# GpSimd layer-norm statistics: scalar-constant instructions replaced by tensor-tensor instructions over constant tiles

A Trainium2 kernel in raw Bass, reviewed for correctness before it was run.

## The reference

~~~python
import numpy as np
import jax
import jax.numpy as jnp
def _softmax(x, axis=-1):
    return jax.nn.softmax(x, axis=axis)
def _gelu(x):
    return jax.nn.gelu(x, approximate=True)
def _silu(x):
    return jax.nn.silu(x)
def _sigmoid(x):
    return jax.nn.sigmoid(x)
def _layernorm(x, axis=-1, eps=1e-05):
    m = jnp.mean(x, axis=axis, keepdims=True)
    v = jnp.var(x, axis=axis, keepdims=True)
    return (x - m) / jnp.sqrt(v + eps)
def _scatter_add(tgt, idx, src, axis=0):
    return tgt.at[idx].add(src)
def _segment_sum(src, seg, n):
    return jax.ops.segment_sum(src, seg, n)
kernel_name = 'mk_metaformer_d1_conv_nhwc128_r4_08de2f'
def setup_inputs(seed: int=0):
    np.random.seed(seed)
    _w = jnp.asarray
    def _rec_inputs():
        import jax
        import jax.numpy as jnp
        _gk = jax.random.key(seed)
        x = -0.0002091 + 1 * jax.random.normal(jax.random.fold_in(_gk, 1), (16, 56, 56, 32), jnp.float32)
        return x
    x = _rec_inputs()
    def _L0_conv_setup():
        import jax, jax.numpy as jnp
        import numpy as np
        WS, SHIFT, HEADS = (7, 3, 4)
        def _rel_index(ws):
            coords = np.stack(np.meshgrid(np.arange(ws), np.arange(ws), indexing='ij')).reshape(2, -1)
            rel = (coords[:, :, None] - coords[:, None, :]).transpose(1, 2, 0)
            rel[:, :, 0] += ws - 1
            rel[:, :, 1] += ws - 1
            rel[:, :, 0] *= 2 * ws - 1
            return rel.sum(-1)
        def _attn_mask(H, W, ws, shift):
            img = np.zeros((H, W))
            cnt = 0
            sl = (slice(0, -ws), slice(-ws, -shift), slice(-shift, None))
            for h in sl:
                for w in sl:
                    img[h, w] = cnt
                    cnt += 1
            mw = img.reshape(H // ws, ws, W // ws, ws).transpose(0, 2, 1, 3).reshape(-1, ws * ws)
            diff = mw[:, None, :] - mw[:, :, None]
            return np.where(diff != 0, -100.0, 0.0).astype(np.float32)
        key = jax.random.key(seed)
        ks = jax.random.split(key, 5)
        B, H, W, C = (16, 56, 56, 32)
        x = jax.random.normal(ks[0], (B, H, W, C), dtype=jnp.float32)
        w_qkv = jax.random.normal(ks[1], (C, 3 * C), dtype=jnp.float32) * 0.02
        b_qkv = jnp.zeros((3 * C,), dtype=jnp.float32)
        w_proj = jax.random.normal(ks[2], (C, C), dtype=jnp.float32) * 0.02
        b_proj = jnp.zeros((C,), dtype=jnp.float32)
        rel_table = jax.random.normal(ks[3], ((2 * WS - 1) ** 2, HEADS), dtype=jnp.float32) * 0.02
        return {'x': x, 'w_qkv': w_qkv, 'b_qkv': b_qkv, 'w_proj': w_proj, 'b_proj': b_proj, 'rel_table': rel_table}
    _L0_conv_all = _L0_conv_setup()
    _L0_conv_in = {k: v for k, v in _L0_conv_all.items() if k in ('w_qkv', 'b_qkv', 'w_proj', 'b_proj', 'rel_table')}
    del _L0_conv_all
    def _L0_ffn_setup():
        import jax, jax.numpy as jnp
        import numpy as np
        B, N, D, C, E, K = (8, 2048, 32, 32, 8, 2)
        key = jax.random.key(seed)
        k0, k1, k2 = jax.random.split(key, 3)
        x = jax.random.normal(k0, (B, N, D), dtype=jnp.float32)
        router_w = jax.random.normal(k1, (D, E), dtype=jnp.float32) * 0.05
        router_b = jnp.zeros((E,), dtype=jnp.float32)
        expert_w = jax.random.normal(k2, (E, D, C), dtype=jnp.float32) * (1.0 / np.sqrt(D))
        expert_b = jnp.zeros((E, C), dtype=jnp.float32)
        return {'x': x, 'router_w': router_w, 'router_b': router_b, 'expert_w': expert_w, 'expert_b': expert_b}
    _L0_ffn_all = _L0_ffn_setup()
    _L0_ffn_in = {k: v for k, v in _L0_ffn_all.items() if k in ('router_w', 'router_b', 'expert_w', 'expert_b')}
    del _L0_ffn_all
    return {'x': x, 'L0_conv_w_qkv': _L0_conv_in['w_qkv'], 'L0_conv_b_qkv': _L0_conv_in['b_qkv'], 'L0_conv_w_proj': _L0_conv_in['w_proj'], 'L0_conv_b_proj': _L0_conv_in['b_proj'], 'L0_conv_rel_table': _L0_conv_in['rel_table'], 'L0_ffn_router_w': _L0_ffn_in['router_w'], 'L0_ffn_router_b': _L0_ffn_in['router_b'], 'L0_ffn_expert_w': _L0_ffn_in['expert_w'], 'L0_ffn_expert_b': _L0_ffn_in['expert_b']}
def reference(x, L0_conv_w_qkv, L0_conv_b_qkv, L0_conv_w_proj, L0_conv_b_proj, L0_conv_rel_table, L0_ffn_router_w, L0_ffn_router_b, L0_ffn_expert_w, L0_ffn_expert_b):
    import jax
    import jax.numpy as jnp
    def _L0_conv_ref(x, w_qkv, b_qkv, w_proj, b_proj, rel_table):
        import jax, jax.numpy as jnp
        import numpy as np
        WS, SHIFT, HEADS = (7, 3, 4)
        def _rel_index(ws):
            coords = np.stack(np.meshgrid(np.arange(ws), np.arange(ws), indexing='ij')).reshape(2, -1)
            rel = (coords[:, :, None] - coords[:, None, :]).transpose(1, 2, 0)
            rel[:, :, 0] += ws - 1
            rel[:, :, 1] += ws - 1
            rel[:, :, 0] *= 2 * ws - 1
            return rel.sum(-1)
        def _attn_mask(H, W, ws, shift):
            img = np.zeros((H, W))
            cnt = 0
            sl = (slice(0, -ws), slice(-ws, -shift), slice(-shift, None))
            for h in sl:
                for w in sl:
                    img[h, w] = cnt
                    cnt += 1
            mw = img.reshape(H // ws, ws, W // ws, ws).transpose(0, 2, 1, 3).reshape(-1, ws * ws)
            diff = mw[:, None, :] - mw[:, :, None]
            return np.where(diff != 0, -100.0, 0.0).astype(np.float32)
        B, H, W, C = x.shape
        ws, shift, nh = (WS, SHIFT, HEADS)
        d = C // nh
        scale = d ** (-0.5)
        N = ws * ws
        mask = jnp.asarray(_attn_mask(H, W, ws, shift))
        rel_idx = _rel_index(ws).reshape(-1)
        xs = jnp.roll(x, (-shift, -shift), axis=(1, 2))
        xw = xs.reshape(B, H // ws, ws, W // ws, ws, C).transpose(0, 1, 3, 2, 4, 5).reshape(-1, N, C)
        Bn = xw.shape[0]
        qkv = (xw @ w_qkv + b_qkv).reshape(Bn, N, 3, nh, d).transpose(2, 0, 3, 1, 4)
        q, k, v = (qkv[0] * scale, qkv[1], qkv[2])
        attn = jax.nn.softmax(jnp.einsum('bhnd,bhmd->bhnm', q, k), axis=-1)
        bias = rel_table[rel_idx].reshape(N, N, nh).transpose(2, 0, 1)
        attn = attn + bias[None]
        nW = mask.shape[0]
        attn = (attn.reshape(Bn // nW, nW, nh, N, N) + mask[None, :, None]).reshape(Bn, nh, N, N)
        out = jnp.einsum('bhnm,bhmd->bhnd', attn, v).transpose(0, 2, 1, 3).reshape(Bn, N, C)
        out = out @ w_proj + b_proj
        out = out.reshape(B, H // ws, W // ws, ws, ws, C).transpose(0, 1, 3, 2, 4, 5).reshape(B, H, W, C)
        return jnp.roll(out, (shift, shift), axis=(1, 2))
    def _L0_ffn_ref(x, router_w, router_b, expert_w, expert_b):
        import jax, jax.numpy as jnp
        import numpy as np
        B, N, D, C, E, K = (8, 2048, 32, 32, 8, 2)
        router_probs = jax.nn.softmax(x @ router_w + router_b, axis=-1)
        top_p, top_i = jax.lax.top_k(router_probs, K)
        top_p = top_p / jnp.sum(top_p, axis=-1, keepdims=True)
        expert_out = jnp.einsum('bnd,edc->bnec', x, expert_w) + expert_b
        gathered = jnp.take_along_axis(expert_out, top_i[..., None], axis=2)
        return jnp.einsum('bnk,bnkc->bnc', top_p, gathered)
    def _gn(v, G=32, eps=1e-05):
        B_, H_, W_, C_ = v.shape
        g = v.reshape(B_, H_, W_, G, C_ // G)
        m = jnp.mean(g, axis=(1, 2, 4), keepdims=True)
        s = jnp.var(g, axis=(1, 2, 4), keepdims=True)
        return ((g - m) / jnp.sqrt(s + eps)).reshape(v.shape)
    def _ln_c(v, eps=1e-06):
        m = jnp.mean(v, axis=-1, keepdims=True)
        s = jnp.var(v, axis=-1, keepdims=True)
        return (v - m) / jnp.sqrt(s + eps)
    def _ln_t(v, eps=1e-05):
        m = jnp.mean(v, axis=-1, keepdims=True)
        s = jnp.var(v, axis=-1, keepdims=True)
        return (v - m) / jnp.sqrt(s + eps)
    def _to_tokens(v):
        B_, H_, W_, C_ = v.shape
        return v.reshape(B_, H_ * W_, C_)
    def _from_tokens(t, like):
        return t.reshape(like.shape)
    x = x + _L0_conv_ref(_ln_c(x), L0_conv_w_qkv, L0_conv_b_qkv, L0_conv_w_proj, L0_conv_b_proj, L0_conv_rel_table)
    t = _to_tokens(x)
    t = t + _L0_ffn_ref(_ln_t(t), L0_ffn_router_w, L0_ffn_router_b, L0_ffn_expert_w, L0_ffn_expert_b)
    x = _from_tokens(t, x)
    return x
_drawn_inputs = setup_inputs
def setup_inputs(seed=0):
    import zlib
    import numpy as np
    out = dict(_drawn_inputs(seed))
    spreads = {'L0_conv_b_qkv': (0.0, 0.1),
     'L0_conv_b_proj': (0.0, 0.716),
     'L0_ffn_router_b': (0.0, 0.44),
     'L0_ffn_expert_b': (0.0, 0.8)}
    factors = {'L0_conv_rel_table': 200.0}
    for name, (base, spread) in spreads.items():
        noise = np.random.default_rng([zlib.crc32(name.encode()), seed]).standard_normal(out[name].shape)
        drawn = base * np.exp(spread * noise) if base else spread * noise
        out[name] = jnp.asarray(drawn.astype(out[name].dtype))
    for name, factor in factors.items():
        out[name] = (out[name] * factor).astype(out[name].dtype)
    return out
~~~

## The kernel before

This version passed the check below.

Parts that the change does not touch are left out, as marked.

~~~python
from contextlib import ExitStack
import numpy as np
import concourse.bass as bass
from concourse import mybir
F32 = mybir.dt.float32
F32R = mybir.dt.float32r
BF16 = mybir.dt.bfloat16
ALU = mybir.AluOpType
ACT = mybir.ActivationFunctionType
AX = mybir.AxisListType.X
IMAGES, SIDE, C = 16, 56, 32
WS, SHIFT, HEADS = 7, 3, 4
D = C // HEADS
SCALE = float(D) ** -0.5
N = WS * WS
E = 8
UNITS = 16
ROWS = 2 * SIDE
A = 4
Q = 16
TOK = A * WS
COLS = Q * N
HALF = COLS // 2
EVEN = N + 1
PAD = 64
SLOT = 32
HN = HEADS * N
GROUPS = 4
LN1_EPS, LN2_EPS = 1e-6, 1e-5
BELOW_ALL = -3.0e38
ROW_CUTS = ((0, 48), (48, 53), (53, 56))
COL_CUTS = ((0, 25), (25, 28))
TRANSFERS = 2 * len(ROW_CUTS) * len(COL_CUTS)
PRE_FILLS = 12
TOKEN_FILLS = 5
WEIGHT_FILLS = 19
AHEAD = 6
MIX_PRODUCTS = (5, 9, 13, 16)
SHIFT_STEP = 2
TOP2_STEPS = 22
PROBS_STEP = 15
GAP_STEP = 9
NORM1 = ("load", "norm1_center", "norm1_square", "norm1_scale")
PRE_ORDER = ("keep", "xt", "xt", "prepare", "qk", "qk", "qk", "qk", "place", "v", "v", "ob", "ob", "obt", "obt")
LATE = ("replicate", "wt", "mix", "mix_drain", "final", "store")
SIDE_TASKS = {
# ... lines 47 to 60 left out
PROLOGUE = tuple((0, name) for name in NORM1 + ("keep",)) + ((1, "load"),) + tuple(
# ... lines 62 to 64 left out
TAIL = ((0, 6), (1, 2), (0, 2), (1, 2), (0, 3), (1, 1), (0, 3), (1, 1), (0, 3), (1, 1), (0, 7), (1, 12), (2, 24))
class Unit:
    def __init__(self, n, slab, par, number=None):
        self.n, self.slab, self.par = n, slab, par
        self.number = number
    def has_before(self, back):
        return self.number is None or self.number >= back
    def has_after(self):
        return self.number is None or self.number < UNITS - 1
    def after(self):
        return Unit(self.n + 1, None, None)
    def before(self, back):
        return Unit(self.n - back, None, None)
def fixed(n):
    return Unit(n, n // 2, n % 2, n)
def in_loop(it, offset):
    return Unit(it * 2 + offset, it + offset // 2, offset % 2)
def macro_step(older, post, att, ahead, next_unit):
    def side(place):
        for name, i in SIDE_TASKS.get(place, ()):
            unit = (next_unit if name in NORM1 else ahead if name in PRE_ORDER else
                    older if name in LATE else post)
            if unit is not None:
                yield name, unit, i
    for s in range(Q):
        yield "scores", att, s
        yield from side((s, 0))
        unit, q = (att, s + AHEAD) if s + AHEAD < Q else (ahead, s + AHEAD - Q)
        if unit is not None:
            yield "maximum", unit, q
            if q % 4 == 3:
                yield "split", unit, q // 4
        if s % 4 == 1:
            unit = att if s > 1 else post
            if unit is not None:
                yield "invert", unit, 2 * ((s // 4 - 1) % GROUPS) + 1
        yield from side((s, 1))
        yield "pv", att, s
        if s % 4 == SHIFT_STEP:
            g = (s // 4 + 1) % GROUPS
            if g or ahead is not None:
                yield "shift", att if g else ahead, g
        if s % 4 == 0:
            unit = att if s else post
            if unit is not None:
                yield "spread_sums", unit, (s // 4 - 1) % GROUPS
                yield "invert", unit, 2 * ((s // 4 - 1) % GROUPS)
# ... lines 112 to 114 left out
def program(eng):
    unit = [fixed(n) for n in range(UNITS)] + [None, None]
    seen = []
    for n, name in PROLOGUE:
# ... lines 119 to 123 left out
    yield "shift", unit[0], 0
    yield from macro_step(None, None, *unit[0:3])
    yield from macro_step(None, *unit[0:4])
    yield from macro_step(*unit[0:5])
    yield from macro_step(*unit[1:6])
# ... lines 129 to 146 left out
def shape_constants():
# ... lines 148 to 150 left out
    for kind in range(4):
        for g in range(2):
            region = late(ii) * (kind & 1) + 2 * late(jj) * ((kind >> 1) & g)
            mask[PAD * g:PAD * g + N, kind, :N] = np.where(region[:, None] != region[None, :], -100.0, 0.0)
    shift_sel = np.zeros((128, 4, 2, 2, PAD), np.float32)
    for part in range(2):
# ... lines 157 to 166 left out
    rank = np.tile(np.arange(E, 0, -1, dtype=np.float32), (128, 1))
# ... lines 168 to 172 left out
CONST_COLS = {"ident": 128, "mask": 4 * PAD, "rank": E}
CONST_BF16_COLS = {"identb": 128, "first3": 128, "shift_sel": 4 * 2 * 128, "weight_sel": E * 128}
WEIGHT_COLS = {"wq": 128, "wk": 128, "biases": 4, "wv": 4 * C, "w_proj_o": 2 * C, "w_proj_b": 4 * 128,
# ... lines 176 to 201 left out
        for b in range(2):
            for h in range(HEADS):
                w_proj_b[b, h % 2, a, :, b, h // 2, a, :] = w_proj[D * h:D * h + D]
    for g in range(2):
        for h in range(HEADS):
            w_proj_o[h, g, :, g, :] = w_proj[D * h:D * h + D]
    rows = lambda t, n: np.ascontiguousarray(t).reshape(n, -1)
    return side_by_side({
        "wq": rows(wq, 128), "wk": rows(wk, 128), "biases": rows(biases, 128), "wv": rows(wv, 128),
        "w_proj_o": rows(w_proj_o, 128), "w_proj_b": rows(w_proj_b, 128), "wr": rows(wr, 128),
        "rb": np.broadcast_to(router_b, (128, E)), "bv_raw": np.broadcast_to(b_qkv[2 * C:], (3, C)),
        "eb_raw": rows(eb_raw, 96), "we": rows(we, 128),
    }, WEIGHT_COLS)
def metaformer_block(nc, x, weights, rel_table, consts, consts_bf16, out):
    with ExitStack() as ctx:
        def sb(name, shape, dt=F32):
            return ctx.enter_context(nc.sbuf_tensor(name, shape, dt))
        def bank(name):
            return ctx.enter_context(nc.psum_tensor(name, [128, 512], F32))
        weight_tile = sb("weight_tile", [128, sum(WEIGHT_COLS.values())])
        const_tile = sb("const_tile", [128, sum(CONST_COLS.values())])
        const_bf16_tile = sb("const_bf16_tile", [128, sum(CONST_BF16_COLS.values())], BF16)
        part = {}
        for tile, cols in ((weight_tile, WEIGHT_COLS), (const_tile, CONST_COLS), (const_bf16_tile, CONST_BF16_COLS)):
            c0 = 0
            for name, n in cols.items():
                part[name] = tile[:, c0:c0 + n]
                c0 += n
        ident, identb, first3 = part["ident"], part["identb"], part["first3"]
        mask = part["mask"].rearrange("p (k n) -> p k n", k=4)
        rank = part["rank"][0:ROWS, :]
        shift_sel = part["shift_sel"].rearrange("p (q s m) -> p q s m", q=4, s=2)
        weight_sel = part["weight_sel"][0:96, :].rearrange("p (s a m) -> p s a m", s=2, a=A)
        wq, wk = part["wq"], part["wk"]
        wv = part["wv"].rearrange("p (g s c) -> p g s c", g=2, s=2)
        w_proj_o = part["w_proj_o"].rearrange("p (g c) -> p g c", g=2)
        w_proj_b = part["w_proj_b"].rearrange("p (b s a c) -> p b s a c", b=2, s=2, a=A)
        wr = part["wr"].rearrange("p (a e) -> p a e", a=A)
        we = part["we"].rearrange("p (s c) -> p s c", s=2)
        biases = part["biases"]
        rb = part["rb"][0:ROWS, :]
        eb_raw, bv_raw = part["eb_raw"][0:96, :], part["bv_raw"][0:3, :]
        rel_raw = sb("rel_raw", [128, WS, WS, HEADS])
        bt = sb("bt", [128, HEADS, 4, PAD])
        eb_rest = sb("eb_rest", [96, 128])
        eb = sb("eb", [96, 3, 128], BF16)
        bv_rest = sb("bv_rest", [3, C])
        bv_parts = sb("bv_parts", [3, 3, C], BF16)
        bv_rows = sb("bv_rows", [3, 2, C])
        bv = sb("bv", [128, Q, C], BF16)
        minus_half = sb("minus_half", [ROWS, TOK])
        xin = sb("xin", [ROWS, A, WS, C])
        x_kept = [sb(f"x_kept{i}", [ROWS, A, WS, C]) for i in range(2)]
        xc1 = sb("xc1", [ROWS, WS, A, C])
        sq = sb("sq", [ROWS, WS, A, C])
        st1 = sb("st1", [ROWS, 5, TOK])
        xt = sb("xt", [128, Q, WS, WS])
        qp, kp = sb("qp", [128, Q, N]), sb("kp", [128, Q, PAD])
        qbd = [sb(f"qbd{i}", [128, Q, HEADS, N]) for i in range(2)]
        kz = [sb(f"kz{i}", [128, Q, A, PAD]) for i in range(2)]
        vb = [sb(f"vb{i}", [128, Q, 2, HEADS, SLOT]) for i in range(2)]
        obs = sb("obs", [128, 8, 2, 2, 2, 16])
        obt = [sb(f"obt{i}", [128, 2, 8, N]) for i in range(2)]
        mx = [sb(f"mx{i}", [2 * N, 2, 4, A]) for i in range(2)]
        ms = [sb(f"ms{i}", [2 * N, 2, 2, 16], BF16) for i in range(2)]
        mr = [sb(f"mr{i}", [128, HN], BF16) for i in range(2)]
        pt = [sb(f"pt{i}", [128, 2, HEADS, N]) for i in range(2)]
        oe = [sb(f"oe{i}", [128, 4, 2, N]) for i in range(2)]
        rz = [sb(f"rz{i}", [128, 4, 2, N]) for i in range(2)]
        on = sb("on", [128, 2, Q, N])
        waited = sb("waited", [1, 1])
        ym = sb("ym", [128, WS, ROWS])
        x2 = [sb(f"x2_{i}", [ROWS, A, WS, C]) for i in range(2)]
        xc2 = sb("xc2", [ROWS, WS, A, C])
        st2 = sb("st2", [ROWS, 5, TOK])
        x2t = sb("x2t", [128, COLS])
        logits, pick1, pick2 = (sb(n, [ROWS, TOK, E]) for n in ("logits", "pick1", "pick2"))
        tmp, mixw, mix_rest = (sb(n, [ROWS, TOK, E]) for n in ("tmp", "mixw", "mix_rest"))
        top = sb("top", [ROWS, 8, TOK])
        w_parts = sb("w_parts", [ROWS, WS, 3, A * E], BF16)
        wt = sb("wt", [96, COLS], BF16)
        x4 = sb("x4", [128, A, COLS])
        zt = sb("zt", [128, A, HALF])
        ps_max, ps_scores, ps_pv = bank("ps_max"), bank("ps_scores"), bank("ps_pv")
        ps_pre, ps_acc = bank("ps_pre"), bank("ps_acc")
        ps_token, ps_weight = bank("ps_token"), [bank(f"ps_weight{i}") for i in range(2)]
        per_unit = {
            "x_loaded": 16 * TRANSFERS, "x_kept_ready": 16, "out_stored": 16 * TRANSFERS,
            "sum1": 1, "mean1": 1, "centered1": 1, "squared1": 1, "sqsum1": 1, "var1": 1,
            "rstd1": 1, "normed1": 1,
            "sum2": 1, "mean2": 1, "centered2": 1, "squared2": 1, "sqsum2": 1, "var2": 1,
            "rstd2": 1, "normed2": 1,
            "pre_filled": PRE_FILLS, "pre_drained": PRE_FILLS,
            "q_placed": 16 * A * HEADS, "k_placed": 16 * A,
            "max_filled": Q, "max_taken": Q, "shift_rounded": GROUPS, "shift_split": GROUPS,
            "shift_turned": GROUPS, "shift_rows_ready": GROUPS,
            "scores_filled": Q, "probs_ready": Q, "pv_done": Q, "pv_drained": GROUPS,
            "sums_spread": GROUPS, "sums_inverted": 2 * GROUPS, "o_normed": 2 * GROUPS,
            "projected": 2, "y_drained": 2, "sum_drained": 2,
            "token_filled": TOKEN_FILLS, "token_drained": TOKEN_FILLS,
            "weight_filled": WEIGHT_FILLS, "weight_drained": WEIGHT_FILLS,
            "top2_step": TOP2_STEPS, "gap_exp": 1, "x4_first": 16 * A, "x4_ready": 16 * 3, "mixed": 4,
        }
        def sem(name):
            return ctx.enter_context(nc.semaphore(name))
        x_loaded = sem("x_loaded")
        x_kept_ready = sem("x_kept_ready")
        out_stored = sem("out_stored")
        sum1 = sem("sum1")
        mean1 = sem("mean1")
        centered1 = sem("centered1")
        squared1 = sem("squared1")
        sqsum1 = sem("sqsum1")
        var1 = sem("var1")
        rstd1 = sem("rstd1")
        normed1 = sem("normed1")
        sum2 = sem("sum2")
        mean2 = sem("mean2")
        centered2 = sem("centered2")
        squared2 = sem("squared2")
        sqsum2 = sem("sqsum2")
        var2 = sem("var2")
        rstd2 = sem("rstd2")
        normed2 = sem("normed2")
        pre_filled = sem("pre_filled")
        pre_drained = sem("pre_drained")
        q_placed = sem("q_placed")
        k_placed = sem("k_placed")
        max_filled = sem("max_filled")
        max_taken = sem("max_taken")
        shift_rounded = sem("shift_rounded")
        shift_split = sem("shift_split")
        shift_turned = sem("shift_turned")
        shift_rows_ready = sem("shift_rows_ready")
        scores_filled = sem("scores_filled")
        probs_ready = sem("probs_ready")
        pv_done = sem("pv_done")
        pv_drained = sem("pv_drained")
        sums_spread = sem("sums_spread")
        sums_inverted = sem("sums_inverted")
        o_normed = sem("o_normed")
        projected = sem("projected")
        y_drained = sem("y_drained")
        sum_drained = sem("sum_drained")
        token_filled = sem("token_filled")
        token_drained = sem("token_drained")
        weight_filled = sem("weight_filled")
        weight_drained = sem("weight_drained")
        top2_step = sem("top2_step")
        gap_exp = sem("gap_exp")
        x4_first = sem("x4_first")
        x4_ready = sem("x4_ready")
        mixed = sem("mixed")
        zeroed = sem("zeroed")
        zeroed_even = sem("zeroed_even")
        zeroed_odd = sem("zeroed_odd")
        odd_v_zeroed = sem("odd_v_zeroed")
        consts_loaded = sem("consts_loaded")
        weights_loaded = sem("weights_loaded")
        rel_zeroed = sem("rel_zeroed")
        rel_loaded = sem("rel_loaded")
        weight_step = sem("weight_step")
        weights_ready = sem("weights_ready")
        def upto(name, unit, i=None):
            k = per_unit[name]
            return unit.n * k + (k if i is None else i + 1)
        def over(s, n):
            return s.unsqueeze(2).to_broadcast([s.shape[0], s.shape[1], n])
        def pieces(dram, tile, unit):
            view = tile.rearrange("p j k c -> p (j k) c")
            for b in range(2):
                for r0, r1 in ROW_CUTS:
                    for c0, c1 in COL_CUTS:
                        h = (r0 + SHIFT) % SIDE
                        w = (TOK * unit.par + c0 + SHIFT) % SIDE
                        yield (view[SIDE * b + r0:SIDE * b + r1, c0:c1, :],
                               dram[unit.slab * 2 + b, h:h + r1 - r0, w:w + c1 - c0, :])
# ... lines 379 to 395 left out
        def _(sp):
            def load(v, _):
                if v.has_before(1):
                    sp.wait_ge(centered1, upto("centered1", v.before(1)))
                    sp.wait_ge(x_kept_ready, upto("x_kept_ready", v.before(1)))
                for tile, dram in pieces(x, xin, v):
                    sp.dma_start(tile, dram).then_inc(x_loaded, 16)
            def keep(v, _):
                sp.wait_ge(x_loaded, upto("x_loaded", v))
# ... lines 405 to 408 left out
            def place(v, _):
                sp.wait_ge(pre_drained, upto("pre_drained", v, 5))
                if v.has_before(2):
                    sp.wait_ge(scores_filled, upto("scores_filled", v.before(2)))
                if v.number == 0:
                    sp.wait_ge(zeroed, 1)
                    sp.wait_ge(zeroed_even, 1)
                if v.number == 1:
                    sp.wait_ge(zeroed_odd, 1)
                for h in range(HEADS):
                    for a in range(A):
                        r = slice(C * a + D * h, C * a + D * h + D)
                        sp.dma_start(qbd[v.par][r, :, h, :], qp[r, :, :]).then_inc(q_placed, 16)
                for a in range(A):
                    r = slice(C * a, C * a + C)
                    sp.dma_start(kz[v.par][r, :, a, :], kp[r, :, :]).then_inc(k_placed, 16)
            def replicate(w, _):
                sp.wait_ge(token_drained, upto("token_drained", w, 3))
                if w.has_before(1):
                    sp.wait_ge(mixed, upto("mixed", w.before(1)))
                for a in range(A):
                    sp.dma_start(x4[0:C, a, :], x2t[C * a:C * a + C, :]).then_inc(x4_first, 16)
                sp.wait_ge(x4_first, upto("x4_first", w))
                for e in range(1, 4):
                    sp.dma_start(x4[C * e:C * e + C, :, :].rearrange("p a t -> p (a t)"),
                                 x4[0:C, :, :].rearrange("p a t -> p (a t)")).then_inc(x4_ready, 16)
            def store(w, _):
                sp.wait_ge(weight_drained, upto("weight_drained", w))
                for tile, dram in pieces(out, x2[w.par], w):
                    sp.dma_start(dram, tile).then_inc(out_stored, 16)
            for step, unit, i in program(sp):
                if step == "load":
                    load(unit, i)
                    if unit.number == 0:
                        sp.wait_ge(rel_zeroed, 1)
                        for dst, src in rel_list:
                            sp.dma_start(dst, src).then_inc(rel_loaded, 16)
                elif step == "keep":
                    keep(unit, i)
                elif step == "place":
                    place(unit, i)
                elif step == "replicate":
                    replicate(unit, i)
                elif step == "store":
                    store(unit, i)
            sp.wait_ge(out_stored, UNITS * per_unit["out_stored"])
        @block.gpsimd
        def _(pool):
            def norm1_center(v, _):
                pool.wait_ge(sum1, upto("sum1", v))
                nc.gpsimd.tensor_scalar(st1[:, 1, :], st1[:, 0, :], -1.0 / C, None, ALU.mult).then_inc(mean1, 1)
                pool.wait_ge(mean1, upto("mean1", v))
                if v.has_before(1):
                    pool.wait_ge(pre_filled, upto("pre_filled", v.before(1), 1))
                nc.gpsimd.tensor_tensor(
                    xc1[:, :, :, :], xin.rearrange("p j k c -> p k j c"),
                    st1[:, 1, :].rearrange("p (j k) -> p k j", j=A).unsqueeze(3).to_broadcast([ROWS, WS, A, C]),
                    ALU.add).then_inc(centered1, 1)
            def norm1_scale(v, _):
                pool.wait_ge(sqsum1, upto("sqsum1", v))
                nc.gpsimd.tensor_scalar(st1[:, 3, :], st1[:, 2, :], 1.0 / C, LN1_EPS, ALU.mult, ALU.add).then_inc(var1, 1)
                pool.wait_ge(var1, upto("var1", v))
                nc.gpsimd.tensor_tensor(st1[:, 4, :], st1[:, 3, :], minus_half[:, :], ALU.pow).then_inc(rstd1, 1)
                pool.wait_ge(rstd1, upto("rstd1", v))
                pool.wait_ge(squared1, upto("squared1", v))
                xc = xc1[:, :, :, :].rearrange("p k j c -> p (k j) c")
                nc.gpsimd.tensor_tensor(xc, xc, over(st1[:, 4, :], C), ALU.mult).then_inc(normed1, 1)
            def norm2_center(w, _):
                pool.wait_ge(sum2, upto("sum2", w))
                nc.gpsimd.tensor_scalar(st2[:, 1, :], st2[:, 0, :], -1.0 / C, None, ALU.mult).then_inc(mean2, 1)
                pool.wait_ge(mean2, upto("mean2", w))
                if w.has_before(1):
                    pool.wait_ge(token_filled, upto("token_filled", w.before(1), 3))
                nc.gpsimd.tensor_tensor(
                    xc2[:, :, :, :], x2[w.par].rearrange("p j k c -> p k j c"),
                    st2[:, 1, :].rearrange("p (j k) -> p k j", j=A).unsqueeze(3).to_broadcast([ROWS, WS, A, C]),
                    ALU.add).then_inc(centered2, 1)
            def norm2_scale(w, _):
                pool.wait_ge(sqsum2, upto("sqsum2", w))
                nc.gpsimd.tensor_scalar(st2[:, 3, :], st2[:, 2, :], 1.0 / C, LN2_EPS, ALU.mult, ALU.add).then_inc(var2, 1)
                pool.wait_ge(var2, upto("var2", w))
                nc.gpsimd.tensor_tensor(st2[:, 4, :], st2[:, 3, :], minus_half[:, :], ALU.pow).then_inc(rstd2, 1)
                pool.wait_ge(rstd2, upto("rstd2", w))
                pool.wait_ge(squared2, upto("squared2", w))
                xc = xc2[:, :, :, :].rearrange("p k j c -> p (k j) c")
                nc.gpsimd.tensor_tensor(xc, xc, over(st2[:, 4, :], C), ALU.mult).then_inc(normed2, 1)
            def invert(u, i):
                g, half = divmod(i, 2)
                quads = slice(2 * half, 2 * half + 2)
                pool.wait_ge(sums_inverted, upto("sums_inverted", u, i))
                if i == 0:
                    if u.has_before(1):
                        pool.wait_ge(projected, upto("projected", u.before(1), 1))
                nc.gpsimd.tensor_tensor(
                    on[:, :, 4 * g + 2 * half:4 * g + 2 * half + 2, :], oe[g % 2][:, quads, :, :].rearrange("p q s n -> p s q n"),
                    rz[g % 2][:, quads, :, :].rearrange("p q s n -> p s q n"), ALU.mult).then_inc(o_normed, 1)
            at = [0]
            def link(ins, w):
                ins.then_inc(top2_step, 1)
                pool.wait_ge(top2_step, upto("top2_step", w, at[0]))
                at[0] += 1
            def top2(w, i):
                tt = nc.gpsimd.tensor_tensor
                if i == 5:
                    at[0] = PROBS_STEP
                    pool.wait_ge(top2_step, upto("top2_step", w, PROBS_STEP - 1))
                    link(tt(pick1[:, :, :], pick1[:, :, :], over(top[:, 5, :], E), ALU.mult), w)
                    link(tt(pick2[:, :, :], pick2[:, :, :], over(top[:, 4, :], E), ALU.mult), w)
                    link(tt(mixw[:, :, :], pick1[:, :, :], pick2[:, :, :], ALU.add), w)
                    return
                parts = [w_parts[:, :, k, :] for k in range(3)]
                view = lambda t: t[:, :, :].rearrange("p (k j) e -> p k (j e)", j=A)
                whole, rest = view(mixw), view(mix_rest)
                if i == 6:
                    if w.has_before(1):
                        pool.wait_ge(weight_filled, upto("weight_filled", w.before(1), 0))
                    link(tt(parts[0], view(pick1), view(pick2), ALU.add), w)
                    link(tt(rest, whole, parts[0], ALU.subtract), w)
                else:
                    link(tt(parts[1], whole, parts[0], ALU.subtract), w)
                    link(tt(parts[2], rest, parts[1], ALU.subtract), w)
                    assert at[0] == TOP2_STEPS, at[0]
            nc.gpsimd.memset(minus_half[:, :], -0.5)
            nc.gpsimd.memset(qbd[0][:, :, :, :], 0.0)
            nc.gpsimd.memset(kz[0][:, :, :, :], 0.0).then_inc(zeroed_even, 1)
            for step, unit, i in program(pool):
                if step == "norm1_center":
                    norm1_center(unit, i)
                elif step == "norm1_scale":
                    norm1_scale(unit, i)
                elif step == "norm2_center":
                    norm2_center(unit, i)
                elif step == "norm2_scale":
                    norm2_scale(unit, i)
                elif step == "invert":
                    invert(unit, i)
                elif step == "top2" and i >= 5:
                    top2(unit, i)
                elif step == "place" and unit.number == 0:
                    nc.gpsimd.memset(qbd[1][:, :, :, :], 0.0)
                    nc.gpsimd.memset(kz[1][:, :, :, :], 0.0)
                    nc.gpsimd.memset(mr[1][:, :], 0.0).then_inc(zeroed_odd, 1)
        @block.scalar
        def _(act):
            def norm1_square(v, _):
                if v.has_before(3):
                    act.wait_ge(sqsum2, upto("sqsum2", v.before(3)))
                else:
                    if v.has_before(1):
                        act.wait_ge(sqsum1, upto("sqsum1", v.before(1)))
                act.wait_ge(centered1, upto("centered1", v))
                nc.scalar.activation(sq[:, :, :, :], xc1[:, :, :, :], ACT.Square).then_inc(squared1, 1)
            def norm2_square(w, _):
                if w.number is None or w.number + 2 < UNITS:
                    act.wait_ge(sqsum1, upto("sqsum1", Unit(w.n + 2, None, None)))
                else:
                    act.wait_ge(sqsum2, upto("sqsum2", w.before(1)))
                act.wait_ge(centered2, upto("centered2", w))
                nc.scalar.activation(sq[:, :, :, :], xc2[:, :, :, :], ACT.Square).then_inc(squared2, 1)
            def xt_drain(v, i):
                act.wait_ge(pre_filled, upto("pre_filled", v, i))
                k0, k1 = (0, 4) if i == 0 else (4, 7)
                if i == 0:
                    if v.has_before(1):
                        act.wait_ge(pre_filled, upto("pre_filled", v.before(1), 7))
                nc.scalar.copy(xt[:, :, k0:k1, :].rearrange("p q k i -> p k q i"),
                                    pre_bank(v, i)[:, 0:(k1 - k0) * ROWS].rearrange("p (k q i) -> p k q i", q=Q, i=WS)).then_inc(pre_drained, 1)
            def qk_drain(v, i):
                act.wait_ge(pre_filled, upto("pre_filled", v, 2 + i))
                src = pre_bank(v, 2 + i)[:, 0:HALF].rearrange("p (q n) -> p q n", n=N)
                if i < 2:
                    if v.has_before(1):
                        act.wait_ge(q_placed, upto("q_placed", v.before(1)))
# ... lines 582 to 710 left out
        def _(dve):
            def norm1_center(v, _):
                dve.wait_ge(x_loaded, upto("x_loaded", v))
                if v.has_before(1):
                    dve.wait_ge(centered1, upto("centered1", v.before(1)))
                nc.vector.tensor_reduce(st1[:, 0, :], xin.rearrange("p j k c -> p (j k) c"), AX, ALU.add).then_inc(sum1, 1)
            def norm1_scale(v, _):
                dve.wait_ge(squared1, upto("squared1", v))
                if v.has_before(1):
                    dve.wait_ge(normed1, upto("normed1", v.before(1)))
                nc.vector.tensor_reduce(st1[:, 2, :], sq[:, :, :, :].rearrange("p k j c -> p (k j) c"), AX, ALU.add).then_inc(sqsum1, 1)
            def norm2_center(w, _):
                dve.wait_ge(token_drained, upto("token_drained", w, 1))
                if w.has_before(1):
                    dve.wait_ge(centered2, upto("centered2", w.before(1)))
                nc.vector.tensor_reduce(st2[:, 0, :], x2[w.par].rearrange("p j k c -> p (j k) c"), AX, ALU.add).then_inc(sum2, 1)
            def norm2_scale(w, _):
                dve.wait_ge(squared2, upto("squared2", w))
                if w.has_before(1):
                    dve.wait_ge(normed2, upto("normed2", w.before(1)))
                nc.vector.tensor_reduce(st2[:, 2, :], sq[:, :, :, :].rearrange("p k j c -> p (k j) c"), AX, ALU.add).then_inc(sqsum2, 1)
            def maximum(u, q):
                dve.wait_ge(max_filled, upto("max_filled", u, q))
# ... lines 734 to 736 left out
            def split(u, g):
# ... lines 738 to 742 left out
                else:
                    if u.has_before(1):
                        dve.wait_ge(shift_turned, upto("shift_turned", u.before(1), g + 2))
                nc.vector.tensor_scalar(hi, m, -1.0, None, ALU.mult).then_inc(shift_rounded, 1)
                dve.wait_ge(shift_rounded, upto("shift_rounded", u, g))
                nc.vector.scalar_tensor_tensor(out=lo, in0=m, scalar=-1.0, in1=hi, op0=ALU.mult,
                                                    op1=ALU.subtract).then_inc(shift_split, 1)
            def spread_sums(u, g):
# ... lines 751 to 766 left out
            def residual(w, i):
# ... lines 768 to 774 left out
                nc.vector.tensor_tensor(
                    x2[w.par][:, :, k0:k1, :].rearrange("p j k c -> p k j c"),
                    ps_token[0:ROWS, 0:(k1 - k0) * 128].rearrange("p (k j c) -> p k j c", j=A, c=C),
                    x_kept[w.par][:, :, k0:k1, :].rearrange("p j k c -> p k j c"), ALU.add).then_inc(token_drained, 1)
            def router(w, _):
                dve.wait_ge(token_filled, upto("token_filled", w, 4))
                nc.vector.tensor_tensor(
                    logits[:, :, :], ps_token[0:ROWS, 0:TOK * E].rearrange("p (t e) -> p t e", e=E),
                    rb[:, :].unsqueeze(1).to_broadcast([ROWS, TOK, E]), ALU.add).then_inc(token_drained, 1)
            at = [0]
            def link(ins, w):
# ... lines 786 to 788 left out
            def at_largest(w, vals, m):
                link(nc.vector.tensor_reduce(top[:, m, :], vals, AX, ALU.max), w)
                link(nc.vector.tensor_tensor(tmp[:, :, :], vals, over(top[:, m, :], E), ALU.is_equal), w)
                link(nc.vector.tensor_tensor(tmp[:, :, :], tmp[:, :, :],
                                             rank[:, :].unsqueeze(1).to_broadcast([ROWS, TOK, E]), ALU.mult), w)
            def first_of_them(w, r, pick):
                link(nc.vector.tensor_reduce(top[:, r, :], tmp[:, :, :], AX, ALU.max), w)
                link(nc.vector.tensor_tensor(pick, tmp[:, :, :], over(top[:, r, :], E), ALU.is_equal), w)
            def top2(w, i):
# ... lines 798 to 804 left out
                elif i == 1:
                    first_of_them(w, 7, pick1[:, :, :])
                    link(V.scalar_tensor_tensor(out=logits[:, :, :], in0=pick1[:, :, :], scalar=BELOW_ALL,
                                                in1=logits[:, :, :], op0=ALU.mult, op1=ALU.add), w)
                elif i == 2:
                    at_largest(w, logits[:, :, :], 1)
# ... lines 811 to 816 left out
                else:
                    dve.wait_ge(gap_exp, upto("gap_exp", w))
                    link(V.tensor_scalar(top[:, 4, :], top[:, 3, :], 1.0, None, ALU.add), w)
                    link(V.reciprocal(top[:, 5, :], top[:, 4, :]), w)
                    link(tt(top[:, 4, :], top[:, 3, :], top[:, 5, :], ALU.mult), w)
                    assert at[0] == PROBS_STEP
            def mix(w, i):
# ... lines 824 to 835 left out
                nc.vector.tensor_tensor(tokens if eh else zt[:, a, :], ps_weight[(1 + i) % 2][:, 0:HALF], tokens,
                                        ALU.mult).then_inc(weight_drained, 1)
            def final(w, i):
                dve.wait_ge(weight_filled, upto("weight_filled", w, 17 + i))
                k0, k1 = (0, 4) if i == 0 else (4, 7)
                tokens = x2[w.par][:, :, k0:k1, :].rearrange("p j k c -> p k j c")
                nc.vector.tensor_tensor(
                    tokens, ps_weight[(17 + i) % 2][0:ROWS, 0:(k1 - k0) * 128].rearrange("p (k j c) -> p k j c", j=A, c=C),
                    tokens, ALU.add).then_inc(weight_drained, 1)
            V = nc.vector
            def ones(buf):
# ... lines 847 to 855 left out
            def prepare():
                dve.wait_ge(weights_loaded, 32)
                dve.wait_ge(consts_loaded, 16)
                chain(V.tensor_scalar(biases[:, 3:4], biases[:, 0:1], SCALE, None, ALU.mult))
                chain(V.tensor_copy(eb[:, 0, :], eb_raw))
                chain(V.tensor_tensor(eb_rest[:, :], eb_raw, eb[:, 0, :], ALU.subtract))
# ... lines 862 to 866 left out
                chain(V.tensor_tensor(bv_parts[:, 2, :], bv_rest[:, :], bv_parts[:, 1, :], ALU.subtract))
                chain(V.tensor_scalar(bv_rows[:, 0, :], bv_parts[:, 0, :], ident[0:3, 0:1], None, ALU.mult))
                chain(V.scalar_tensor_tensor(out=bv_rows[:, 1, :], in0=bv_parts[:, 1, :], scalar=ident[0:3, 1:2],
                                            in1=bv_rows[:, 0, :], op0=ALU.mult, op1=ALU.add))
                chain(V.scalar_tensor_tensor(out=bv_rows[:, 0, :], in0=bv_parts[:, 2, :], scalar=ident[0:3, 2:3],
                                            in1=bv_rows[:, 1, :], op0=ALU.mult, op1=ALU.add))
                chain(V.tensor_copy(bv[0:3, :, :], bv_rows[:, 0, :].unsqueeze(1).to_broadcast([3, Q, C])))
                dve.wait_ge(rel_loaded, 16 * len(rel_list))
                for h in range(HEADS):
                    for kind in range(4):
                        ins = V.tensor_tensor(
                            bt[:, h, kind, 0:N].rearrange("p (j i) -> p j i", j=WS),
                            rel_raw[:, ::-1, ::-1, h].rearrange("p i j -> p j i"),
                            mask[:, kind, 0:N].rearrange("p (j i) -> p j i", j=WS), ALU.add)
                ins.then_inc(weights_ready, 1)
            V.memset(rel_raw[:, :, :, :], 0.0).then_inc(rel_zeroed, 1)
# ... lines 883 to 1136 left out
def kernel(x, L0_conv_w_qkv, L0_conv_b_qkv, L0_conv_w_proj, L0_conv_b_proj, L0_conv_rel_table,
# ... lines 1138 to 1152 left out
    args = [nc.dram_tensor(name, a.shape, mybir.dt.from_np(a.dtype), kind="ExternalInput").ap()
            for name, a in arrays.items()]
    args.append(nc.dram_tensor("out", (IMAGES, SIDE, SIDE, C), F32, kind="ExternalOutput").ap())
# ... lines 1156 to 1158 left out
~~~

## The change

The change takes the small per-token statistics of both layer norms off `tensor_scalar` on GpSimd and does them with `tensor_tensor` against tiles that hold the constants. Four more `[ROWS, TOK]` tiles are filled once, beside `minus_half`, with -1/C, 1/C and the two epsilons. The fused multiply and add of the variance becomes two instructions, joined by the new semaphores `meansq1` and `meansq2`. The arithmetic and the rest of the pipeline are meant to stay as they were.

~~~diff
--- before.py
+++ after.py
@@ -248,9 +248,10 @@
         bv_rest = sb("bv_rest", [3, C])
         bv_parts = sb("bv_parts", [3, 3, C], BF16)
         bv_rows = sb("bv_rows", [3, 2, C])
         bv = sb("bv", [128, Q, C], BF16)
-        minus_half = sb("minus_half", [ROWS, TOK])
+        minus_half, minus_1_c, plus_1_c, eps1, eps2 = (
+            sb(n, [ROWS, TOK]) for n in ("minus_half", "minus_1_c", "plus_1_c", "eps1", "eps2"))
         xin = sb("xin", [ROWS, A, WS, C])
         x_kept = [sb(f"x_kept{i}", [ROWS, A, WS, C]) for i in range(2)]
         xc1 = sb("xc1", [ROWS, WS, A, C])
         sq = sb("sq", [ROWS, WS, A, C])
@@ -286,11 +287,11 @@
         ps_pre, ps_acc = bank("ps_pre"), bank("ps_acc")
         ps_token, ps_weight = bank("ps_token"), [bank(f"ps_weight{i}") for i in range(2)]
         per_unit = {
             "x_loaded": 16 * TRANSFERS, "x_kept_ready": 16, "out_stored": 16 * TRANSFERS,
-            "sum1": 1, "mean1": 1, "centered1": 1, "squared1": 1, "sqsum1": 1, "var1": 1,
+            "sum1": 1, "mean1": 1, "centered1": 1, "squared1": 1, "sqsum1": 1, "meansq1": 1, "var1": 1,
             "rstd1": 1, "normed1": 1,
-            "sum2": 1, "mean2": 1, "centered2": 1, "squared2": 1, "sqsum2": 1, "var2": 1,
+            "sum2": 1, "mean2": 1, "centered2": 1, "squared2": 1, "sqsum2": 1, "meansq2": 1, "var2": 1,
             "rstd2": 1, "normed2": 1,
             "pre_filled": PRE_FILLS, "pre_drained": PRE_FILLS,
             "q_placed": 16 * A * HEADS, "k_placed": 16 * A,
             "max_filled": Q, "max_taken": Q, "shift_rounded": GROUPS, "shift_split": GROUPS,
@@ -311,16 +312,18 @@
         mean1 = sem("mean1")
         centered1 = sem("centered1")
         squared1 = sem("squared1")
         sqsum1 = sem("sqsum1")
+        meansq1 = sem("meansq1")
         var1 = sem("var1")
         rstd1 = sem("rstd1")
         normed1 = sem("normed1")
         sum2 = sem("sum2")
         mean2 = sem("mean2")
         centered2 = sem("centered2")
         squared2 = sem("squared2")
         sqsum2 = sem("sqsum2")
+        meansq2 = sem("meansq2")
         var2 = sem("var2")
         rstd2 = sem("rstd2")
         normed2 = sem("normed2")
         pre_filled = sem("pre_filled")
@@ -455,9 +458,9 @@
         @block.gpsimd
         def _(pool):
             def norm1_center(v, _):
                 pool.wait_ge(sum1, upto("sum1", v))
-                nc.gpsimd.tensor_scalar(st1[:, 1, :], st1[:, 0, :], -1.0 / C, None, ALU.mult).then_inc(mean1, 1)
+                nc.gpsimd.tensor_tensor(st1[:, 1, :], st1[:, 0, :], minus_1_c[:, :], ALU.mult).then_inc(mean1, 1)
                 pool.wait_ge(mean1, upto("mean1", v))
                 if v.has_before(1):
                     pool.wait_ge(pre_filled, upto("pre_filled", v.before(1), 1))
                 nc.gpsimd.tensor_tensor(
@@ -465,18 +468,20 @@
                     st1[:, 1, :].rearrange("p (j k) -> p k j", j=A).unsqueeze(3).to_broadcast([ROWS, WS, A, C]),
                     ALU.add).then_inc(centered1, 1)
             def norm1_scale(v, _):
                 pool.wait_ge(sqsum1, upto("sqsum1", v))
-                nc.gpsimd.tensor_scalar(st1[:, 3, :], st1[:, 2, :], 1.0 / C, LN1_EPS, ALU.mult, ALU.add).then_inc(var1, 1)
+                nc.gpsimd.tensor_tensor(st1[:, 3, :], st1[:, 2, :], plus_1_c[:, :], ALU.mult).then_inc(meansq1, 1)
+                pool.wait_ge(meansq1, upto("meansq1", v))
+                nc.gpsimd.tensor_tensor(st1[:, 3, :], st1[:, 3, :], eps1[:, :], ALU.add).then_inc(var1, 1)
                 pool.wait_ge(var1, upto("var1", v))
                 nc.gpsimd.tensor_tensor(st1[:, 4, :], st1[:, 3, :], minus_half[:, :], ALU.pow).then_inc(rstd1, 1)
                 pool.wait_ge(rstd1, upto("rstd1", v))
                 pool.wait_ge(squared1, upto("squared1", v))
                 xc = xc1[:, :, :, :].rearrange("p k j c -> p (k j) c")
                 nc.gpsimd.tensor_tensor(xc, xc, over(st1[:, 4, :], C), ALU.mult).then_inc(normed1, 1)
             def norm2_center(w, _):
                 pool.wait_ge(sum2, upto("sum2", w))
-                nc.gpsimd.tensor_scalar(st2[:, 1, :], st2[:, 0, :], -1.0 / C, None, ALU.mult).then_inc(mean2, 1)
+                nc.gpsimd.tensor_tensor(st2[:, 1, :], st2[:, 0, :], minus_1_c[:, :], ALU.mult).then_inc(mean2, 1)
                 pool.wait_ge(mean2, upto("mean2", w))
                 if w.has_before(1):
                     pool.wait_ge(token_filled, upto("token_filled", w.before(1), 3))
                 nc.gpsimd.tensor_tensor(
@@ -484,9 +489,11 @@
                     st2[:, 1, :].rearrange("p (j k) -> p k j", j=A).unsqueeze(3).to_broadcast([ROWS, WS, A, C]),
                     ALU.add).then_inc(centered2, 1)
             def norm2_scale(w, _):
                 pool.wait_ge(sqsum2, upto("sqsum2", w))
-                nc.gpsimd.tensor_scalar(st2[:, 3, :], st2[:, 2, :], 1.0 / C, LN2_EPS, ALU.mult, ALU.add).then_inc(var2, 1)
+                nc.gpsimd.tensor_tensor(st2[:, 3, :], st2[:, 2, :], plus_1_c[:, :], ALU.mult).then_inc(meansq2, 1)
+                pool.wait_ge(meansq2, upto("meansq2", w))
+                nc.gpsimd.tensor_tensor(st2[:, 3, :], st2[:, 3, :], eps2[:, :], ALU.add).then_inc(var2, 1)
                 pool.wait_ge(var2, upto("var2", w))
                 nc.gpsimd.tensor_tensor(st2[:, 4, :], st2[:, 3, :], minus_half[:, :], ALU.pow).then_inc(rstd2, 1)
                 pool.wait_ge(rstd2, upto("rstd2", w))
                 pool.wait_ge(squared2, upto("squared2", w))
@@ -527,9 +534,11 @@
                 else:
                     link(tt(parts[1], whole, parts[0], ALU.subtract), w)
                     link(tt(parts[2], rest, parts[1], ALU.subtract), w)
                     assert at[0] == TOP2_STEPS, at[0]
-            nc.gpsimd.memset(minus_half[:, :], -0.5)
+            for tile, value in ((minus_half, -0.5), (minus_1_c, -1.0 / C), (plus_1_c, 1.0 / C), (eps1, LN1_EPS),
+                                (eps2, LN2_EPS)):
+                nc.gpsimd.memset(tile[:, :], value)
             nc.gpsimd.memset(qbd[0][:, :, :, :], 0.0)
             nc.gpsimd.memset(kz[0][:, :, :, :], 0.0).then_inc(zeroed_even, 1)
             for step, unit, i in program(pool):
                 if step == "norm1_center":
~~~

## The check

The check is the build for the chip, then a run in the instruction-level simulator with its race detector on. The run must end, and the outputs must be finite and agree with the reference within bounds. The ways it can end:

A. it passes
B. a data race: two accesses to the same memory (SBUF, PSUM or DRAM) that nothing orders, a PSUM bank conflict among them
C. a semaphore race: a wait that different increments can meet, or an increment or clear that is not ordered with a wait and can change what the wait sees
D. deadlock or hang: instructions wait on each other for ever, whether the build finds the cycle, the simulator stops, or the run times out
E. NaN or inf turns up in an output or on the way
F. wrong values: finite, but they differ from the reference by more than the check allows
G. a read of memory that was never written or still holds another tile's data, or an access out of bounds
H. the build refuses the kernel: no space, an operand or instruction that the hardware rules do not allow, or a check of the builder such as low-precision accumulation
I. the chip stops the program with an error

## The review, before the run

**Start-up fills against first uses (least trusted).** GpSimd now fills `minus_half`, `minus_1_c`, `plus_1_c`, `eps1` and `eps2`, then `qbd[0]` and `kz[0]`. Only the last memset signals, with `.then_inc(zeroed_even, 1)`. The visible waiter on that semaphore is SP's `place`; GpSimd never waits on it.

The old `minus_half` also had no signal of its own. Its first reader was the `pow` in `norm1_scale`. By then the queue had passed `pool.wait_ge(mean1, ...)` and `pool.wait_ge(var1, ...)`. Those increments come from GpSimd instructions issued after the memset, so they cover it under in-order completion.

The same test for each new tile:
- `plus_1_c` is first read in `norm1_scale` of unit 0. That follows the `mean1` wait, so it is covered.
- `eps1` is read after the `mean1` and `meansq1` waits, so it is covered.
- `eps2` is read much later, so it is covered.
- `minus_1_c` is read by the first GpSimd compute instruction after the memsets: `tensor_tensor(st1[:, 1, :], st1[:, 0, :], minus_1_c[:, :], ALU.mult)`. The only wait in front of it is `pool.wait_ge(sum1, upto("sum1", v))`.

`sum1` is raised by VectorE's reduce, which waits on `x_loaded`. The unit-0 load on SP has no wait, because `has_before(1)` is false. No visible edge leads from a GpSimd memset to `sum1`. The memset and the read of `minus_1_c` are therefore ordered by program order alone.

Program order looks insufficient here. Every other visible GpSimd write-then-read pair has a covering wait: `mean1`, `var1`, `rstd1`, and `link` with `top2_step`. The new `meansq1` follows the same habit. VectorE does likewise, waiting on its own `token_drained` before `norm2_center`. The Trainium skill's "GPSIMD Engine Reference" says that consecutive Pool instructions are not a barrier between its cores and that a dependency across cores needs a wait. Here both instructions use the same partitions, so the chip may well read the right value. A detector that follows semaphores would still report the pair. The remaining doubt is whether it accepts GpSimd program order, or a hidden VectorE preamble line waits on `zeroed_even`.

**Semaphore counts.** `meansq1` and `meansq2` each gain one increment per unit, and `per_unit` says 1. The wait is `upto` = n + 1 on the engine that increments, directly after the increment. Neither deadlock nor ambiguity follows.

**`st1` and `st2` reuse.** Row 3 is now written twice. The second write waits on `meansq`, and `pow` waits on `var`. The next unit's first write comes after `rstd` of the previous unit was waited for. VectorE rewrites row 2 only after `normed` of the previous unit, which follows the read. Row 1 is protected through `sum`, which waits on the previous `centered`. All are safe.

**SBUF space.** Each tile takes 28 × 4 = 112 bytes per partition, so four add 448. The allocations, with hidden weight widths inferred from their views, sum to about 211,360 bytes before the change. The usable size is about 208 KiB = 212,992 (the Trainium skill, "SBUF — State Buffer"). The new total of about 211,810 leaves roughly 1.1 KB. With 32-byte rounding it is near 212,030 and still fits.

**Operands.** All are fp32, `[112, 28]`, starting at partition 0, in SBUF. `tensor_tensor` with `mult` and `add` is already used on GpSimd.

**Numerics.** 1/32 is a power of two, so the product is exact. Adding epsilon rounds as before. The memsets write whole tiles, so nothing is read unwritten if the simulator runs the queue in order.

**Other buffers.** `xc1`, `xc2`, `sq`, the PSUM banks and the DMAs keep their waits unchanged.

Chances: A 24%, B 69%, C 1%, D 1%, E 1%, F 1%, G 1%, H 2%, I 0%.

Forecast: B

## The result

The version failed with a data race.

~~~text
RaceCondition: Single-core race (core 0)
READ(minus_1_c) without proper synchronization with prior op WRITE(minus_1_c) which is Pool instruction #6, but this READ is only synchronized with Pool instructions through #4.
Prior Instruction I-860 :  PL Memset out=[dt.float32@minus_1_c_set:[[28, 112], [1, 28]]] mode=Const constant=3170893824 
Current Instruction I-867 :  PL TensorTensor wait:S[sum1]>=1 out=[dt.float32@st1_set+28:[[140, 112], [1, 28]]] in=[dt.float32@st1_set:[[140, 112], [1, 28]], dt.float32@minus_1_c_set:[[28, 112], [1, 28]]] op=AluOpType.mult  update:S[mean1]++1
~~~

## The repair

A later version passed the same check. Against the failing version:

~~~diff
--- before.py
+++ after.py
@@ -534,18 +534,19 @@
                 else:
                     link(tt(parts[1], whole, parts[0], ALU.subtract), w)
                     link(tt(parts[2], rest, parts[1], ALU.subtract), w)
                     assert at[0] == TOP2_STEPS, at[0]
             for tile, value in ((minus_half, -0.5), (minus_1_c, -1.0 / C), (plus_1_c, 1.0 / C), (eps1, LN1_EPS),
                                 (eps2, LN2_EPS)):
                 nc.gpsimd.memset(tile[:, :], value)
             nc.gpsimd.memset(qbd[0][:, :, :, :], 0.0)
             nc.gpsimd.memset(kz[0][:, :, :, :], 0.0).then_inc(zeroed_even, 1)
+            pool.wait_ge(zeroed_even, 1)
             for step, unit, i in program(pool):
                 if step == "norm1_center":
                     norm1_center(unit, i)
                 elif step == "norm1_scale":
                     norm1_scale(unit, i)
                 elif step == "norm2_center":
                     norm2_center(unit, i)
                 elif step == "norm2_scale":
                     norm2_scale(unit, i)
~~~

## Why

The fault is a missing edge between one start-up fill and its first reader, both on GpSimd. The fill loop runs `nc.gpsimd.memset(tile[:, :], value)` for five tiles without any increment. The only signal in that stretch is on the last memset, `nc.gpsimd.memset(kz[0][:, :, :, :], 0.0).then_inc(zeroed_even, 1)`. In the failing version the visible GpSimd code never waits on `zeroed_even`.

`PROLOGUE` begins with `NORM1` for unit 0, so the first computing step on GpSimd is `norm1_center`. There the change put `nc.gpsimd.tensor_tensor(st1[:, 1, :], st1[:, 0, :], minus_1_c[:, :], ALU.mult)`. The wait in front of it is `pool.wait_ge(sum1, upto("sum1", v))`. VectorE raises `sum1` after its reduction of `xin`, and that chain starts at SP's load. No visible step of it waits for a GpSimd memset.

The message fits this exactly:
- `wait:S[sum1]>=1` means `n * 1 + 1 = 1`, so the reader belongs to unit 0.
- `st1_set+28` with a row of 140 elements is `st1[:, 1, :]`, because each of the five rows holds 28.
- The constant 3170893824 is 0xBD000000, which is -1/32 in fp32. That is the fill of `minus_1_c`.
- The write is Pool instruction #6, while the read is synchronized only through #4.

Which instruction #4 is, and what covers it, is not shown.

The version before did not have this pair. Its first computing step was `tensor_scalar` with the immediate `-1.0 / C`, which reads no filled tile. The one constant tile that GpSimd filled, `minus_half`, was first read by `ALU.pow`. By then GpSimd had waited on `mean1` and `var1`, both raised by its own instructions issued after the memset. `plus_1_c`, `eps1` and `eps2` in the new version are also first read after the `mean1` wait. Of the new tiles, only `minus_1_c` is read by the very instruction that raises `mean1`, so that wait comes too late for it.

The repair is one line, `pool.wait_ge(zeroed_even, 1)`, placed after the last memset and before the loop over `program(pool)`. The increment hangs on the last of the start-up memsets. The Trainium skill's "GPSIMD Engine Reference" says an instruction completes only when all eight cores are done, with its writes landed. "TensorE: Matmul & The Clock Gate" says each core works in strict FIFO order. Completion of the `kz[0]` fill therefore covers the five constant tiles and `qbd[0]`.

This adds a real ordering edge and does not merely silence the check. SP's own wait on `zeroed_even` in `place` is unaffected, since the increment and the threshold are unchanged. The price is that GpSimd holds its first statistic until the fills have completed on all eight cores; each core already ran its share of them first.

`meansq1`, `meansq2`, the two-step variance and the extra SBUF have nothing to do with the failure. They stand unchanged in the version that passed. An increment on the `minus_1_c` memset with a wait on it would probably also do, but that was not run.

## On a chip

Harm on the chip looks unlikely but is not settled, since no chip run is shown. The skill page on GPSIMD warns of stale reads when a different core wrote the partitions; here the memset and the read cover the same 112 partitions, so each core reads what it wrote. By the code, three more small fills, the long fills of `qbd[0]` and `kz[0]`, and the wait on `sum1` lie in between.

## The review in hindsight

The review named the right tile, the right instruction and the right letter.

The deciding step was to ask of each new constant tile which wait stands between its memset and its first reader, and not to stop at the fact that `minus_half` had worked without a signal. It found why `minus_half` had worked, through the later waits on `mean1` and `var1`. It then saw that `minus_1_c` is read by the first GpSimd compute instruction after the memsets, behind the `sum1` wait alone, and that no visible edge leads from a GpSimd memset to `sum1`.

It left open whether the detector accepts GpSimd program order. The waits on `mean1`, `var1`, `rstd1` and `top2_step` pointed to the answer, and the review used them. The run confirmed that program order alone does not count for this pair.

## What to carry to other kernels

When an immediate is replaced by a constant tile, a memory dependency appears that did not exist before. For every such tile, find its first reader on each engine that reads it and name the wait that covers the fill, on the filling engine too. A neighbouring tile filled the same way proves nothing if its first reader comes later, behind waits that happen to cover it. A wait on the semaphore of an engine other than the filling one orders the fill only if that engine's chain itself waits for the fill or for something known to complete after it.
